# A change to a kernel

A Trainium2 kernel in raw Bass. Each change is traced through the code before it is run; then its result is given, and at the end why.

## The inputs

From the reference program:

~~~python
kernel_name = 'mk_vit_tower_postln_d1_tok_img768_r4_0e045a'
~~~

The reference program's inputs, by name, type and shape:

~~~text
x: float32 [64, 3, 224, 224]
L0_tok_W: float32 [192, 768]
L0_attn_log_slope: float32 [12]
L0_attn_Wq: float32 [192, 192]
L0_attn_Wk: float32 [192, 192]
L0_attn_Wv: float32 [192, 192]
L0_attn_Wo: float32 [192, 192]
L0_attn_Wg1: float32 [192, 16]
L0_attn_Wg2: float32 [16, 192]
L0_attn_ln_w: float32 [192]
L0_attn_ln_b: float32 [192]
L0_ffn_slots: float32 [64, 192]
L0_ffn_scale: float32 [64]
L0_ffn_fc1_weight: float32 [64, 192, 768]
L0_ffn_fc1_bias: float32 [64, 768]
L0_ffn_fc2_weight: float32 [64, 768, 192]
L0_ffn_fc2_bias: float32 [64, 192]
L0_ffn_norm_weight: float32 [192]
~~~

## The kernel

This version passes the check below. Parts that the changes do not touch are left out, as marked.

~~~python
from contextlib import ExitStack
import concourse.bass as bass
from concourse import mybir
F32 = mybir.dt.float32
F32R = mybir.dt.float32r
ALU = mybir.AluOpType
ACT = mybir.ActivationFunctionType
AX = mybir.AxisListType.X
NB, C_IN, IMG, PATCH = 64, 3, 224, 16
GRID = IMG // PATCH
TOK = GRID * GRID
T = TOK // 2
PT = 2 * TOK
NP = NB // 2
D = 192
KP = PATCH * PATCH * C_IN // 128
G = D // 2
H = 12
HD = D // H
HG = H // 2
RANK = 16
ZL, ZT = 32, 64
ZK = ZT + RANK
S = 64
F = 768
FH = F // 2
FJ = F // 128
NU = S // 2
RING = 6
TURNS, REST = NU // RING, NU % RING
# ... lines 31 to 46 stand in the diff
    comb_dram = nc.dram_tensor("comb_dram", [NP, 128, TOK], F32, kind="Internal").ap()
    y2_dram = nc.dram_tensor("y2_dram", [S, 2, NP, D], F32, kind="Internal").ap()
    y2_rows = y2_dram.rearrange("(u s) a p d -> u (s a p) d", s=2)
    out_v = out.rearrange("b t d -> (b t) d").rearrange("(p x m) d -> p m x d", x=4, m=T)
    with ExitStack() as ctx:
        def sb(name, shape):
            return ctx.enter_context(nc.sbuf_tensor(name, shape, F32))
        def sem(name):
            return ctx.enter_context(nc.semaphore(name))
        ps = ctx.enter_context(nc.psum_tensor("ps", [128, 8, BANK], F32))
        yT = sb("yT", [G, 2, S, NB])
        ident = sb("ident", [128, 128])
        b2 = sb("b2", [128, D])
        region_at = nc.sbuf_base
        assert region_at % 32 == 0, region_at
        fence = sb("fence", [128, REGION])
        def placer(at):
            at = [at]
            def place(name, shape, dtype=F32):
                size = 4
                for n in shape[1:]:
                    size *= n
                t = nc.alloc_sbuf_tensor_at(name, shape, dtype, offset=at[0])
                at[0] += -(-size // 32) * 32
                assert at[0] <= region_at + 4 * fence.shape[1], (name, at[0] - region_at)
                return t
            return place
        place = placer(region_at)
        x_sb = place("x_sb", [128, KP, PT])
        xh, xl = place("xh", [128, KP, PT], F32R), place("xl", [128, KP, PT], F32R)
        wh, wl = place("wh", [128, KP, D], F32R), place("wl", [128, KP, D], F32R)
        wqh, wql = place("wqh", [G, 2, D + RANK], F32R), place("wql", [G, 2, D + RANK], F32R)
        wkh, wkl = place("wkh", [G, 2, D], F32R), place("wkl", [G, 2, D], F32R)
# ... lines 80 to 99 stand in the diff
        dist, steps = place("dist", [T, T]), place("steps", [G, T])
        place = placer(region_at)
        w1v, w2v = [], []
        for n in range(RING):
            w1v.append(place(f"w1v{n}", [128, 2, 2, F]))
            w2v.append(place(f"w2v{n}", [128, 2, FJ, D]))
        hg = place("hg", [128, F])
        hgT = place("hgT", [128, FJ, 128])
        y2st = place("y2st", [128, 2, D])
        ybuf = place("ybuf", [G + 1, 2, 2, 2, NB])
        place = placer(region_at)
        y2r = place("y2r", [128, NP, D])
        place = placer(region_at + REST * 4 * (4 * F + 2 * FJ * D))
        cbuf, h2r = place("cbuf", [128, DEEP, TOK]), place("h2r", [T, DEEP, 4, D])
        y2b = place("y2b", [128, DEEP, D])
        res, o_sb = place("res", [T, DEEP, 4, D]), place("o_sb", [T, DEEP, 4, D])
        og = sb("og", [G, 2, PT])
        hb = sb("hb", [T, 4, D])
        t2 = sb("t2", [T, 4, D])
        tok = t2
        h2 = sb("h2", [T, 4, D])
        xn = sb("xn", [T, 4, D])
# ... lines 122 to 128 stand in the diff
        qdec = sb("qdec", [G, 2, T])
        lnw, lnb, nw = sb("lnw", [T, D]), sb("lnb", [T, D]), sb("nw", [T, D])
        slst = sb("slst", [S, 4])
        st1, mv1 = sb("st1", [T, 4, 6]), sb("mv1", [T, 4, 2])
        st2, mv2 = sb("st2", [T, 4, 6]), sb("mv2", [T, 4, 2])
        rstd1, rstd2, rr, ms = (sb(n, [T, 4]) for n in ("rstd1", "rstd2", "rr", "ms"))
        ss, nrm, invn = (sb(n, [T, 4]) for n in ("ss", "nrm", "invn"))
        expo = sb("expo", [128, 4, 4])
        ve = sb("ve", [128, 3 + DEEP, 4])
        Ls, Es, Dn = sb("Ls", [128, TOK]), sb("Es", [128, TOK]), sb("Dn", [128, TOK])
        lmx, lneg, lsum, lrec = (sb(n, [128, 1]) for n in ("lmx", "lneg", "lsum", "lrec"))
        DT = sb("DT", [T, 2, 128])
        Lc, Ec, Cn = (sb(n, [T, 4, S]) for n in ("Lc", "Ec", "Cn"))
        cmx, csum, crec = (sb(n, [T, 4]) for n in ("cmx", "csum", "crec"))
        ysb = sb("ysb", [128, D])
        warm = sb("warm", [1, 2])
        cst = sb("cst", [128, TOK])
        st3, mv3 = sb("st3", [T, DEEP, 4, 6]), sb("mv3", [T, DEEP, 4, 2])
        rstd3, nb3 = sb("rstd3", [T, DEEP, 4]), sb("nb3", [T, DEEP, 4])
        first_loaded, gst_zeroed = sem("first_loaded"), sem("gst_zeroed")
        loaded, ident_st, mask_st, dist_st = sem("loaded"), sem("ident_st"), sem("mask_st"), sem("dist_st")
        expo_st = sem("expo_st")
        zeroed, dec_exp, dec_rdy = sem("zeroed"), sem("dec_exp"), sem("dec_rdy")
        wo_halved, ones_rdy = sem("wo_halved"), sem("ones_rdy")
        sl_st, slT_mm, slT_sb = sem("sl_st"), sem("slT_mm"), sem("slT_sb")
        x_loaded = sem("x_loaded")
        hT_mm, hT_sb = sem("hT_mm"), sem("hT_sb")
# ... lines 156 to 170 stand in the diff
        pv_mm, og_sb = sem("pv_mm"), sem("og_sb")
        wo_mm = sem("wo_mm")
        mv1_rdy, rstd1_rdy = sem("mv1_rdy"), sem("rstd1_rdy")
        t1_rdy, t2_rdy = sem("t1_rdy"), sem("t2_rdy")
        mv2_rdy, rstd2_rdy = sem("mv2_rdy"), sem("rstd2_rdy")
        ms_rdy, rr_rdy = sem("ms_rdy"), sem("rr_rdy")
        ve1_rdy, ve2_rdy, ve3_rdy, ve4_rdy = (sem(n) for n in ("ve1_rdy", "ve2_rdy", "ve3_rdy", "ve4_rdy"))
        h2_rdy, xn_rdy, ss_rdy = sem("h2_rdy"), sem("xn_rdy"), sem("ss_rdy")
# ... lines 179 to 199 left out
        def phase1(eng, step):
# ... lines 201 to 203 left out
            with eng.Fori(3, NP - 1) as i:
                step(i, True, True, True, True, True)
            step(NP - 1, True, True, True, True, False)
            step(NP, False, True, True, True, False)
            step(NP + 1, False, False, True, True, False)
# ... lines 209 to 216 left out
        def phase3(eng, step):
            for n in range(DEEP):
                step(n, n, 0)
            with eng.Fori(1, NP // DEEP) as w:
# ... lines 221 to 226 left out
        def _(sp):
            first = [(slope[:, :], log_slope.partition_broadcast(T)), (rslope[:, :], row_slope), (wst[:, :, :], W)]
            assert len(first) == N_FIRST
            loads = [
                (wqst[:, :, 0:D], Wq), (wqst[:, :, D:D + RANK], Wg1), (wkst[:, :, :], Wk), (wv[:, :, :], Wv),
                (lnb[:, :], ln_b.partition_broadcast(T)), (wo[:, :, :], Wo), (lnw[:, :], ln_w.partition_broadcast(T)),
                (nw[:, :], norm_w.partition_broadcast(T)), (sl[:, :], slots), (slst[:, 3:4], scale),
                (b2[0:S, :], fc2b), (b2[S:128, :], fc2b),
            ] + [(gst[r:r + RANK, :], Wg2) for r in (0, ZL, ZT)]
            assert len(loads) == N_LOADS
            for dst, src in first:
                sp.dma_start(dst, src).then_inc(first_loaded, 16)
            sp.dma_start(x_sb[:, :, :], xT[0]).then_inc(x_loaded, 16)
            sp.wait_ge(gst_zeroed, 1)
            for dst, src in loads:
                sp.dma_start(dst, src).then_inc(loaded, 16)
            def load_weights(u, n):
                sp.dma_start(w1v[n][0:G + 1], fc1[u]).then_inc(w_loaded[n], 16)
                sp.dma_start(w2v[n][:, :, :, :], fc2[u]).then_inc(w_loaded[n], 16)
            def store_h2(j):
                sp.wait_ge(h2_rdy, 4 * j + 4)
                sp.dma_start(h2_dram[j], h2[:, :, :]).then_inc(h2_stored, 16)
            def store_comb(j):
                sp.wait_ge(cb_sb, j + 1)
                sp.dma_start(comb_dram[j], cst[:, :]).then_inc(comb_stored, 16)
            def load_x(i):
                sp.wait_ge(xl_rdy, KP * i)
                sp.dma_start(x_sb[:, :, :], xT[i]).then_inc(x_loaded, 16)
            load_x(1)
            def step(i, c, d):
                if c:
                    store_h2(i - 1)
                load_x(i + 2)
# ... lines 260 to 265 stand in the diff
            store_h2(NP - 3)
# ... lines 267 to 285 stand in the diff
                sp.dma_start(cbuf[:, n], comb_dram[p]).then_inc(cbuf_loaded[n], 16)
            def load_h2(p, n):
                sp.dma_start(h2r[:, n], h2_dram[p]).then_inc(h2r_loaded[n], 16)
            def slot_step(u, n, more):
                sp.wait_ge(y2st_rdy, u + 1)
                sp.dma_start(y2_rows[u], y2st[:, n % 2, :]).then_inc(y2_stored[n % 2], 16)
                if more:
                    load_weights(u + RING, n)
            with sp.Fori(0, TURNS - 1) as v:
# ... lines 295 to 298 left out
            sp.wait_ge(h2_stored, 16 * NP)
            sp.wait_ge(comb_stored, 16 * NP)
# ... lines 301 to 305 left out
            for par in range(2):
                sp.wait_ge(y2_stored[par], 16 * NU // 2)
            for n in range(DEEP):
                c = slice(n * NP // DEEP, (n + 1) * NP // DEEP)
                for a in range(2):
                    sp.dma_start(y2r[64 * a:64 * a + 64, c, :], y2_dram[:, a, c, :]).then_inc(y2r_loaded[n], 16)
            with sp.Fori(0, NP // DEEP - 1) as w:
                for n in range(DEEP):
                    p = DEEP * w + n
                    sp.wait_ge(cmb_mm, p + 1)
                    load_comb(p + DEEP, n)
                    sp.wait_ge(res_rdy, p + 1)
                    load_h2(p + DEEP, n)
            for n in range(DEEP):
                sp.wait_ge(out_stored[n], 16 * (NP // DEEP))
        @block.gpsimd
        def _(pool):
# ... lines 323 to 333 left out
            pool.wait_ge(mask_st, 1)
            pool.affine_select(out=mask[:, :], in_=mask[:, :], compare_op=ALU.is_ge, fill=0.0, base=0,
                               pattern=[[-HD, HG]], channel_multiplier=1).then_inc(mask_st, 1)
            pool.wait_ge(mask_st, 2)
            pool.affine_select(out=mask[:, :], in_=mask[:, :], compare_op=ALU.is_ge, fill=0.0, base=HD - 1,
                               pattern=[[HD, HG]], channel_multiplier=-1).then_inc(mask_st, 1)
            pool.wait_ge(dist_st, 3)
            pool.tensor_scalar(dist[:, :], dist[:, :], 0.0, None, ALU.max).then_inc(dist_st, 1)
            def split_x(i, chunks):
                for k in chunks:
                    pool.wait_ge(xh_rdy, 2 * i + k // (KP // 2) + 1)
                    pool.tensor_tensor(xl[:, k], x_sb[:, k], xh[:, k].bitcast(F32), ALU.subtract)\
                        .then_inc(xl_rdy, 1)
            split_x(0, range(KP))
            pool.wait_ge(dec_exp, H)
            pool.affine_select(out=dec[:, :, :], in_=dec[:, :, :], compare_op=ALU.is_ge, fill=0.0, base=0,
                               pattern=[[0, H], [1, T]], channel_multiplier=-1).then_inc(dec_rdy, 1)
            pool.wait_ge(sl_st, 1)
            pool.wait_ge(expo_st, 4)
            pool.tensor_tensor(slst[:, 1:2], slst[:, 0:1], expo[0:S, 1, 0:1], ALU.pow).then_inc(sl_st, 1)
            pool.wait_ge(sl_st, 2)
            pool.tensor_scalar(slst[:, 1:2], slst[:, 1:2], EPS, None, ALU.max).then_inc(sl_st, 1)
            def step(i, a, c, d, d_before, more):
                if c:
                    first_norm(i - 1)
                if d and not a:
                    dispatch_shift(i - 2)
# ... lines 361 to 384 stand in the diff
                    second_norm(i - 1)
                if d and a:
                    dispatch_shift(i - 2)
                if c:
                    square_norm(i - 1)
                if d and a:
                    dispatch_weights(i - 2)
                if more:
                    split_x(i + 1, range(KP // 2))
                if d and a:
                    combine_weights(i - 2)
                if more:
# ... lines 397 to 405 stand in the diff
                    pool.wait_ge(mv1_rdy, 4 * j + 2 * x + 2)
                    pool.tensor_tensor(ve[0:T, 0, c], mv1[:, c, 1], expo[0:T, 3, c], ALU.add).then_inc(ve1_rdy, 1)
                    pool.wait_ge(ve1_rdy, 2 * j + x + 1)
                    pool.tensor_tensor(rstd1[:, c], ve[0:T, 0, c], expo[0:T, 0, c], ALU.pow).then_inc(rstd1_rdy, 1)
            def second_norm(j):
                pool.wait_ge(mv2_rdy, 4 * j + 4)
                pool.tensor_tensor(ve[0:T, 1], mv2[:, :, 1], expo[0:T, 3], ALU.add).then_inc(ve2_rdy, 1)
                pool.wait_ge(ve2_rdy, j + 1)
                pool.tensor_tensor(rstd2[:, :], ve[0:T, 1], expo[0:T, 0], ALU.pow).then_inc(rstd2_rdy, 1)
            def square_norm(j):
                pool.wait_ge(rstd2_rdy, j + 1)
                pool.tensor_tensor(ms[:, :], mv2[:, :, 1], rstd2[:, :], ALU.mult).then_inc(ms_rdy, 1)
                pool.wait_ge(ms_rdy, 2 * j + 1)
                pool.tensor_tensor(ms[:, :], ms[:, :], rstd2[:, :], ALU.mult).then_inc(ms_rdy, 1)
# ... lines 420 to 423 left out
            def tokens(j):
# ... lines 425 to 427 left out
                for t in range(4):
                    pool.tensor_tensor(tok[0:T, t], xn[0:T, t], invn[:, t:t + 1].to_broadcast([T, D]), ALU.mult)\
                        .then_inc(tok_rdy, 1)
            def dispatch_shift(j):
                pool.wait_ge(lmx_rdy, j + 1)
                pool.tensor_tensor(lneg[:, :], lmx[:, :], expo[:, 2, 0:1], ALU.mult).then_inc(lneg_rdy, 1)
            def dispatch_weights(j):
                pool.wait_ge(lrec_rdy, j + 1)
                pool.tensor_tensor(Dn[:, :], Es[:, :], lrec[:, 0:1].to_broadcast([128, TOK]), ALU.mult).then_inc(Dn_rdy, 1)
            def combine_weights(j):
                pool.wait_ge(crec_rdy, j + 1)
                pool.tensor_tensor(Cn[:, :, :], Ec[:, :, :], crec[:, :].unsqueeze(2).to_broadcast([T, 4, S]),
                                   ALU.mult).then_inc(Cn_rdy, 1)
            phase1(pool, step)
            pool.wait_ge(yT_sb, 2 * NP)
            def slot_step(u, n, v):
                if not (isinstance(u, int) and u < 2):
                    pool.wait_ge(fc1_mm, u - 1)
                src = yT[:, :, :, :].rearrange("p k (u s) b -> p k u s b", s=2)
                pool.tensor_copy(ybuf[0:G, n % 2], src[:, :, u]).then_inc(ybuf_rdy, 1)
# ... lines 448 to 460 left out
            with pool.Fori(0, NP // DEEP - 1) as w:
# ... lines 462 to 466 left out
            for n in range(DEEP):
                out_rstd(NP - DEEP + n, n)
        @block.scalar
        def _(act):
            act.wait_ge(first_loaded, 16 * N_FIRST)
            act.wait_ge(dist_st, 4)
            for h in range(H):
                act.activation(dec[:, h, :], dist[:, :], ACT.Exp, scale=slope[:, h:h + 1]).then_inc(dec_exp, 1)
# ... lines 475 to 481 stand in the diff
            def round_x(i, k):
                act.wait_ge(x_loaded, 16 * i + 16)
                c = slice(k * KP // 2, (k + 1) * KP // 2)
                act.activation(xh[:, c], x_sb[:, c], ACT.Copy).then_inc(xh_rdy, 1)
            for k in range(2):
                round_x(0, k)
            def step(i, a, c, d, d_before, more):
                if a:
                    act.wait_ge(hT_mm, 2 * i + 1)
                    act.activation(hT[:, 0], ps[0:G, 0, 0:PT], ACT.Copy).then_inc(hT_sb, 1)
                    act.wait_ge(hT_sb, 2 * i + 1)
                    act.activation(hTh[:, 0], hT[:, 0], ACT.Copy).then_inc(hTh_rdy, 1)
                if d:
                    act.wait_ge(tokT_mm, i - 1)
                    act.activation(tokT[:, :, :], ps[0:G, 5:7, 0:PT], ACT.Copy).then_inc(tokT_sb, 1)
                if a:
                    act.wait_ge(hT_mm, 2 * i + 2)
                    act.activation(hT[:, 1], ps[0:G, 1, 0:PT], ACT.Copy).then_inc(hT_sb, 1)
                    act.wait_ge(hT_sb, 2 * i + 2)
                    act.activation(hTh[:, 1], hT[:, 1], ACT.Copy).then_inc(hTh_rdy, 1)
                    use_table(ACT.Silu)
# ... lines 503 to 528 stand in the diff
                if more:
                    round_x(i + 1, 0)
                if a:
                    if c:
                        act.wait_ge(og_sb, 2 * i)
                    for g in range(2):
                        act.wait_ge(g_mm, 2 * i + g + 1)
                        act.activation(gt[:, g], ps[0:G, g, 0:PT], ACT.Tanh, scale=0.5).then_inc(g_sb, 1)
                if d:
# ... lines 538 to 550 left out
            def dispatch(j, d_before):
                act.wait_ge(dt_mm, j + 1)
                act.activation(DT[:, :, :], ps[0:T, 1, 0:256].rearrange("p (c s) -> p c s", c=2),
                               ACT.Copy).then_inc(DT_sb, 1)
                act.wait_ge(y_mm, j + 1)
                act.activation(ysb[:, :], ps[:, 7, 0:D], ACT.Copy).then_inc(y_sb, 1)
                if d_before:
                    act.wait_ge(comb_stored, 16 * j)
                act.wait_ge(cb_mm, j + 1)
                act.activation(cst[:, :], ps[:, 4, 0:TOK], ACT.Copy).then_inc(cb_sb, 1)
                act.wait_ge(yT_mm, j + 1)
                for k in range(2):
# ... lines 563 to 572 stand in the diff
                act.activation(hg[:, :].rearrange("p (x f) -> p x f", x=2), ps[:, 0:2, 0:FH], ACT.Gelu)\
                    .then_inc(gelu_rdy, 1)
            phase2(act, slot_step)
            def out_step(p, n, w):
                act.wait_ge(nb3_rdy, p + 1)
                act.wait_ge(rstd3_rdy, p + 1)
                if not at_start(w):
                    act.wait_ge(out_stored[n], 16 * w)
                for t in range(4):
                    act.activation(o_sb[:, n, t], res[:, n, t], ACT.Identity,
                                   bias=nb3[:, n, t:t + 1], scale=rstd3[:, n, t:t + 1]).then_inc(o_rdy, 1)
# ... lines 584 to 586 left out
        @block.vector
        def _(dve):
            dve.memset(ident[:, :], 0.0).then_inc(ident_st, 1)
            dve.memset(mask[:, :], 1.0).then_inc(mask_st, 1)
            for n, e in enumerate((-0.5, 0.5, -1.0, EPS)):
                dve.memset(expo[:, n], e).then_inc(expo_st, 1)
            dve.memset(gst[:, :], 0.0).then_inc(gst_zeroed, 1)
            dve.memset(warm[:, :], 0.0).then_inc(zeroed, 1)
            dve.memset(vpad[:, :, :], 0.0).then_inc(zeroed, 1)
            dve.wait_ge(zeroed, 2)
            dve.tensor_copy(zs[:, :].rearrange("p (a n) -> p a n", a=2), vpad[0:ZK, 0:2, 0:TOK]).then_inc(zeroed, 1)
            dve.wait_ge(first_loaded, 16 * N_FIRST)
            dve.tensor_copy(wh[:, :, :], wst[:, :, :]).then_inc(w_split, 1)
            dve.wait_ge(w_split, 1)
            dve.tensor_tensor(wl[:, :, :], wst[:, :, :], wh[:, :, :].bitcast(F32), ALU.subtract).then_inc(w_split, 1)
            dve.wait_ge(loaded, 16 * N_LOADS)
            dve.tensor_copy(wqh[:, :, :], wqst[:, :, :]).then_inc(w_split, 1)
            dve.tensor_copy(wkh[:, :, :], wkst[:, :, :]).then_inc(w_split, 1)
            dve.tensor_copy(gw[:, :], gst[:, :]).then_inc(w_split, 1)
            dve.wait_ge(w_split, 5)
            dve.tensor_tensor(wql[:, :, :], wqst[:, :, :], wqh[:, :, :].bitcast(F32), ALU.subtract).then_inc(w_split, 1)
            dve.tensor_tensor(wkl[:, :, :], wkst[:, :, :], wkh[:, :, :].bitcast(F32), ALU.subtract).then_inc(w_split, 1)
            low = slice(ZT, ZK)
            dve.tensor_tensor(gw[low, :], gst[low, :], gw[low, :].bitcast(F32), ALU.subtract).then_inc(w_split, 1)
            dve.tensor_scalar(wo[0:G], wo[0:G], 0.5, None, ALU.mult).then_inc(wo_halved, 1)
            dve.tensor_tensor_reduce(out=slq[:, :], in0=sl[:, :], in1=sl[:, :], scale=1.0, scalar=0.0,
                                     op0=ALU.mult, op1=ALU.add, accum_out=slst[:, 0:1]).then_inc(sl_st, 1)
            dve.wait_ge(sl_st, 3)
            dve.reciprocal(slst[:, 2:3], slst[:, 1:2]).then_inc(sl_st, 1)
            dve.wait_ge(sl_st, 4)
            dve.tensor_scalar(slq[:, :], sl[:, :], slst[:, 2:3], slst[:, 3:4], ALU.mult, ALU.mult)\
                .then_inc(sl_st, 1)
            dve.wait_ge(slT_mm, 1)
# ... lines 620 to 625 stand in the diff
                dve.wait_ge(wo_mm, 2 * j + x + 1)
                for t in (2 * x, 2 * x + 1):
                    dve.bn_stats(st1[:, t, :], ps[0:T, 2 + x, (t % 2) * D:(t % 2) * D + D])
            def first_norm(j, x, d):
                statistics(j, x)
                dve.drain()
                for t in (2 * x, 2 * x + 1):
                    dve.bn_aggr(mv1[:, t, :], st1[:, t, :]).then_inc(mv1_rdy, 1)
                if d:
                    dve.wait_ge(tokT_mm, j)
                for t in (2 * x, 2 * x + 1):
                    dve.wait_ge(mv1_rdy, 4 * j + t + 1)
                    dve.scalar_tensor_tensor(t2[0:T, t], ps[0:T, 2 + x, (t % 2) * D:(t % 2) * D + D],
                                             mv1[:, t, 0:1], lnw[:, :], ALU.subtract, ALU.mult)\
                        .then_inc(t1_rdy, 1)
            def residual(j, x):
                dve.wait_ge(rstd1_rdy, 2 * j + x + 1)
                for t in (2 * x, 2 * x + 1):
                    dve.wait_ge(t1_rdy, 4 * j + t + 1)
                    dve.scalar_tensor_tensor(t2[0:T, t], t2[0:T, t], rstd1[:, t:t + 1], hb[0:T, t],
                                             ALU.mult, ALU.add).then_inc(t2_rdy, 1)
# ... lines 647 to 653 left out
            def second_norm(j):
# ... lines 655 to 658 left out
                for t in range(4):
                    dve.tensor_scalar(h2[0:T, t], t2[0:T, t], mv2[:, t, 0:1], rstd2[:, t:t + 1],
                                      ALU.subtract, ALU.mult).then_inc(h2_rdy, 1)
            def slot_tokens(j, d):
# ... lines 663 to 665 left out
                for t in range(4):
                    dve.wait_ge(h2_rdy, 4 * j + t + 1)
                    dve.scalar_tensor_tensor(xn[0:T, t], h2[0:T, t], rr[:, t:t + 1], nw[:, :],
                                             ALU.mult, ALU.mult).then_inc(xn_rdy, 1)
                for t in range(4):
                    dve.wait_ge(xn_rdy, 4 * j + t + 1)
                    dve.tensor_tensor_reduce(out=tok[0:T, t], in0=xn[0:T, t], in1=xn[0:T, t], scale=1.0,
                                             scalar=0.0, op0=ALU.mult, op1=ALU.add,
# ... lines 674 to 698 stand in the diff
                dve.scalar_tensor_tensor(og[:, g], gt[:, g], 1.0, ps[0:G, 5 + g, 0:PT],
                                         ALU.add, ALU.mult).then_inc(og_sb, 1)
            def maxima(j):
                dve.wait_ge(Ls_rdy, j + 1)
                dve.reduce_max(lmx[:, :], Ls[:, :], AX).then_inc(lmx_rdy, 1)
                dve.wait_ge(lt_mm, j + 1)
                lt = ps[0:T, 7, 256:512].rearrange("p (x s) -> p x s", s=S)
                dve.reduce_max(cmx[:, :], lt, AX).then_inc(cmx_rdy, 1)
                dve.wait_ge(cmx_rdy, j + 1)
                dve.tensor_tensor(Lc[:, :, :], lt, cmx[:, :].unsqueeze(2).to_broadcast([T, 4, S]),
                                  ALU.subtract).then_inc(Lc_rdy, 1)
            def sums(j):
# ... lines 711 to 713 left out
                dve.reduce_sum(csum[:, :], Ec[:, :, :], AX).then_inc(csum_rdy, 1)
                dve.wait_ge(csum_rdy, j + 1)
                dve.reciprocal(crec[:, :], csum[:, :]).then_inc(crec_rdy, 1)
            def low_h(i, g):
                dve.wait_ge(hTh_rdy, 2 * i + g + 1)
                dve.tensor_tensor(hTl[:, g], hT[:, g], hTh[:, g].bitcast(F32), ALU.subtract).then_inc(hTl_rdy, 1)
            def step(i, a, c, d, d_before, more):
# ... lines 721 to 734 left out
                    residual_statistics(i - 1, 0)
                    if not a:
                        residual_statistics(i - 1, 1)
                if a:
                    low_h(i, 1)
                    if c:
                        first_norm(i - 1, 1, d)
                    dve.wait_ge(q_mm, 2 * i + 2)
# ... lines 743 to 751 stand in the diff
                    dve.tensor_tensor(hb[:, :, :].rearrange("p (x t) d -> p x t d", x=2),
# ... lines 753 to 769 stand in the diff
                                      mask[:, :].unsqueeze(1).unsqueeze(3).to_broadcast([G, 4, HG, HD]),
# ... lines 771 to 777 stand in the diff
                    decay(i, 2)
                if d and a:
                    sums(i - 2)
                if c:
                    second_norm(i - 1)
                if a:
                    decay(i, 3)
                    gated(i, 0)
# ... lines 786 to 790 left out
            dve.wait_ge(yT_mm, NP)
# ... lines 792 to 819 left out
            def shift(p, n):
                dve.wait_ge(rstd3_rdy, p + 1)
                dve.scalar_tensor_tensor(nb3[:, n], mv3[:, n, :, 0], -1.0, rstd3[:, n],
                                         ALU.mult, ALU.mult).then_inc(nb3_rdy, 1)
            phase3(dve, out_step)
            shift(NP - 1, DEEP - 1)
        @block.tensor
        def _(pe):
            pe.wait_ge(w_split, 2)
            def product(out, hi, lo, x_hi, x_lo, start, stop):
                pe.matmul(out, hi, x_lo, start=start, stop=False)
                pe.matmul(out, lo, x_hi, start=False, stop=False)
                return pe.matmul(out, hi, x_hi, start=False, stop=stop)
            def project(i, g, hi, lo, done, more=0):
                for k in range(2):
                    pe.wait_ge(hTl_rdy, 2 * i + k + 1)
                    c = slice(g * G, (g + 1) * G + more)
                    mm = product(ps[0:G + more, g, 0:PT], hi[:, k, c], lo[:, k, c], hTh[:, k], hTl[:, k],
                                 k == 0, k == 1)
                mm.then_inc(done, 1)
            def gate(i):
                pe.wait_ge(k_sb, 2 * i + 2)
                pe.wait_ge(zh_rdy, 2 * i + 2)
                pe.wait_ge(zl_rdy, i + 1)
                for g in range(2):
                    pe.matmul(ps[0:G, g, 0:PT], gw[:, g * G:(g + 1) * G], zs[:, :], start=True, stop=True)\
                        .then_inc(g_mm, 1)
            def slots_turned():
                pe.wait_ge(ident_st, 2)
                pe.wait_ge(sl_st, 5)
# ... lines 850 to 859 left out
            def embed(i, g, c):
                if c:
                    pe.wait_ge(g_sb, 2 * i - 1 + g)
                for k in range(KP):
                    if g == 0:
                        pe.wait_ge(xl_rdy, KP * i + k + 1)
                    c = slice(g * G, (g + 1) * G)
                    mm = product(ps[0:G, g, 0:PT], wh[:, k, c], wl[:, k, c], xh[:, k], xl[:, k],
                                 k == 0, k == KP - 1)
# ... lines 869 to 895 stand in the diff
                for a in range(2):
                    for g in range(2):
                        mm = pe.transpose(ps[0:T, 5, a * D + g * G:a * D + (g + 1) * G],
                                          kT[:, g, a * TOK:a * TOK + T], ident[0:G, 0:G])
                mm.then_inc(kt_mm, 1)
            def states(i):
                pe.wait_ge(kts_rdy, i + 1)
                pe.wait_ge(v_sb, 2 * i + 2)
                for g, a in ORDER:
                    v = vpad[:, 2 * a].rearrange("p (j q d) -> p j q d", q=4, d=HD)
                    mm = pe.matmul(ps[0:G, 6, (2 * g + a) * G:(2 * g + a + 1) * G]
                                   .rearrange("p (j q d) -> p j q d", q=2, d=HD),
                                   kts[:, a, g * G:(g + 1) * G], v[:, 3 * g:3 * g + 3, 0:4:3, :],
                                   start=True, stop=True)
                mm.then_inc(s_mm, 1)
            def values(i, k):
# ... lines 912 to 918 stand in the diff
                    for odd in range(2):
# ... lines 920 to 926 stand in the diff
                            mm = pe.matmul(out[b], state[:, 2 * g + a, 32 * b:32 * b + 32], qd[:, g, a],
                                           start=False, stop=True)
                mm.then_inc(pv_mm, 1)
            def slot_inputs_turned(j):
                pe.wait_ge(y_sb, j + 1)
                for k in range(2):
                    mm = pe.transpose(ps[0:G, 7, 128 * k:128 * k + 128], ysb[:, k * G:(k + 1) * G], ident[:, :])
                mm.then_inc(yT_mm, 1)
# ... lines 935 to 946 left out
            def logits(j):
                pe.wait_ge(tokT_sb, j + 1)
                for k in range(2):
                    for a in range(2):
                        mm = pe.matmul(ps[64 * a:64 * a + 64, 7, 0:TOK], slT[:, k, :],
                                       tokT[0:G, k, a * TOK:(a + 1) * TOK], start=(k == 0), stop=(k == 1))
# ... lines 953 to 971 left out
            def step(i, a, c, d, d_before, more):
# ... lines 973 to 984 left out
                if a:
# ... lines 986 to 1001 left out
                    project(i, 1, wqh, wql, q_mm, more=RANK)
                    for g in range(2):
                        pe.wait_ge(q_sb, 2 * i + g + 1)
                        if g == 1:
                            pe.wait_ge(z_sb, i + 1)
                        project(i, g, wkh, wkl, k_mm)
                    for t in range(4):
# ... lines 1009 to 1014 left out
                        for k in range(2):
                            mm = pe.matmul(ps[0:T, 4 + 3 * (t // 2), (t % 2) * D:(t % 2) * D + D],
                                           hT[:, k, t * T:(t + 1) * T], wv[:, k], start=(k == 0), stop=(k == 1))
# ... lines 1018 to 1021 left out
                if d:
                    if a:
                        pe.wait_ge(v_sb, 2 * i + 2)
# ... lines 1025 to 1054 left out
            pe.wait_ge(cb_sb, NP)
# ... lines 1056 to 1103 left out
def kernel(**inputs):
# ... lines 1105 to 1108 left out
    x = g["x"].reshape(NP, 2, C_IN, GRID, PATCH, GRID, PATCH).transpose(0, 4, 6, 2, 1, 3, 5)
    arrays = {
        "xT": x.reshape(NP, KP, 128, PT).transpose(0, 2, 1, 3),
        "W": g["L0_tok_W"].T.reshape(KP, 128, D).transpose(1, 0, 2),
# ... lines 1113 to 1116 left out
        "Wg1": g["L0_attn_Wg1"].reshape(2, G, RANK).transpose(1, 0, 2),
# ... lines 1118 to 1123 left out
        "scale": g["L0_ffn_scale"].reshape(S, 1),
# ... lines 1125 to 1137 left out
    out = nc.dram_tensor("out", [NB, TOK, D], F32, kind="ExternalOutput").ap()
# ... lines 1139 to 1141 left out
~~~

## The check

Each version is built for the chip and then run in the instruction-level simulator with its race detector on. The run must end, and the outputs must be finite and agree with the reference within bounds. A version can fail by a data race, a semaphore race, a deadlock, NaN or inf, wrong values, a read of memory that it has not written, or a refusal by the build. The simulator fills memory that was never written with NaN and refuses most reads of bytes that still belong to an earlier tile.

## Change 1, to the kernel above

~~~diff
--- before.py
+++ after.py
@@ -31,16 +31,12 @@
 assert RING % 2 == 0 and REST % 2 == 0
 DEEP = 4
 REGION = 36240
-QM_AT = 4 * (3 * KP * PT + 2 * KP * D + 2 * 2 * (2 * D + RANK) + 9 * 2 * PT)
+STAGE_AT = 4 * 24640
 BANK = 512
 EPS = 1e-5
 ORDER = [(0, 0), (0, 1), (1, 0), (1, 1)]
-UH = HG // 2
-LOW = 2
-EARLY = (3, 2)
-UNIT = [(0, 0), (UH, 0), (0, 1), (UH, 1)]
-UNITS = len(UNIT)
-SC_BANKS = 3
+PAIRS = HG // 2
+SC_AT = 2
 def vit_tower(nc, xT, W, Wq, Wk, Wv, Wo, Wg1, Wg2, log_slope, row_slope, ln_w, ln_b, slots, scale, fc1, fc2, fc2b,
               norm_w, out):
     h2_dram = nc.dram_tensor("h2_dram", [NP, T, 4, D], F32, kind="Internal").ap()
@@ -80,20 +76,17 @@
         hT = place("hT", [G, 2, PT])
         hTh, hTl = place("hTh", [G, 2, PT], F32R), place("hTl", [G, 2, PT], F32R)
         kT = place("kT", [G, 2, PT])
-        kh, kl = place("kh", [G, 2, PT], F32R), place("kl", [G, 2, PT], F32R)
-        qT, ql = place("qT", [G, 2, PT]), place("ql", [G, 2, PT])
-        qh = place("qh", [G, 2, PT], F32R)
-        qmh, qml = place("qmh", [G, 2, HG, PT], F32R), place("qml", [G, 2, HG, PT], F32R)
-        qd = place("qd", [G, 2, 2, T])
+        qm = place("qm", [G, 2, 2, PT])
+        zt, zs, gw = place("zt", [RANK, PT]), place("zs", [ZK, PT], F32R), place("gw", [ZK, D], F32R)
+        kts = place("kts", [T, 2, D])
+        wv = place("wv", [G, 2, D])
+        qs, qd = place("qs", [G, 2, 2, T]), place("qd", [G, 2, 2, T])
+        state = place("state", [G, 4, G])
         vpad = place("vpad", [T, 4, H * 32])
         dec = place("dec", [T, H, T])
         gt = place("gt", [G, 2, PT])
-        zt, zs, gw = place("zt", [RANK, PT]), place("zs", [ZK, PT], F32R), place("gw", [ZK, D], F32R)
-        kts = place("kts", [T, 2, D])
-        state = place("state", [G, 4, G])
-        wv = place("wv", [G, 2, D])
-        p_sb = place("p_sb", [T, 2, UNITS, UH * T])
-        place = placer(region_at + QM_AT)
+        p_sb = place("p_sb", [T, 2, 2, HG * T])
+        place = placer(region_at + STAGE_AT)
         wst = place("wst", [128, KP, D])
         wqst, wkst, gst = place("wqst", [G, 2, D + RANK]), place("wkst", [G, 2, D]), place("gst", [ZK, D])
         sl, slq = place("sl", [S, D]), place("slq", [S, D])
@@ -122,7 +115,7 @@
         tokT = sb("tokT", [G, 2, PT])
         wo = sb("wo", [G, 2, D])
         slT = sb("slT", [G, 2, S])
-        mask = sb("mask", [G, HG])
+        mask, parity = sb("mask", [G, HG]), sb("parity", [G, 2])
         slope, rslope = sb("slope", [T, H]), sb("rslope", [G, 2])
         left = sb("left", [T, 1])
         kdec = sb("kdec", [T, H])
@@ -156,15 +149,12 @@
         xh_rdy, xl_rdy = sem("xh_rdy"), sem("xl_rdy")
         hTh_rdy, hTl_rdy = sem("hTh_rdy"), sem("hTl_rdy")
         k_mm, k_sb = sem("k_mm"), sem("k_sb")
-        kh_rdy, kl_rdy = sem("kh_rdy"), sem("kl_rdy")
-        qh_rdy, ql_rdy, qd_rdy = sem("qh_rdy"), sem("ql_rdy"), sem("qd_rdy")
+        qd_rdy, parity_rdy = sem("qd_rdy"), sem("parity_rdy")
         kt_mm, kts_rdy, s_mm, s_sb = sem("kt_mm"), sem("kts_rdy"), sem("s_mm"), sem("s_sb")
         w_split, tables = sem("w_split"), sem("tables")
         z_sb, zh_rdy, zl_rdy = sem("z_sb"), sem("zh_rdy"), sem("zl_rdy")
         g_mm, g_sb = sem("g_mm"), sem("g_sb")
         q_mm, q_sb = sem("q_mm"), sem("q_sb")
-        qmh_rdy, dqmh_rdy = sem("qmh_rdy"), sem("dqmh_rdy")
-        qml_rdy, qml1_rdy = sem("qml_rdy"), sem("qml1_rdy")
         v_mm, v_sb = sem("v_mm"), sem("v_sb")
         ht_mm, hb_sb = sem("ht_mm"), sem("hb_sb")
         sc_mm, p_rdy = sem("sc_mm"), sem("p_rdy")
@@ -260,6 +250,8 @@
                 if d:
                     store_comb(i - 2)
             step(0, False, False)
+            sp.wait_ge(k_mm, 2)
+            load_weights(5, 5)
             step(1, True, False)
             with sp.Fori(2, NP - 2) as i:
                 step(i, True, True)
@@ -267,19 +259,17 @@
             store_comb(NP - 4)
             sp.wait_ge(hT_mm, 2 * NP)
             load_weights(0, 0)
-            sp.wait_ge(g_mm, 2 * NP)
+            sp.wait_ge(k_mm, 2 * NP)
             load_weights(1, 1)
             store_h2(NP - 2)
-            sp.wait_ge(sc_mm, 4 * UNITS * NP)
+            sp.wait_ge(sc_mm, 4 * NP)
             load_weights(2, 2)
             store_comb(NP - 3)
-            sp.wait_ge(qd_rdy, 2 * NP)
-            load_weights(3, 3)
-            load_weights(4, 4)
             store_comb(NP - 2)
             sp.wait_ge(pv_mm, 4 * NP)
+            load_weights(4, 4)
             sp.wait_ge(og_sb, 2 * NP)
-            load_weights(5, 5)
+            load_weights(3, 3)
             store_h2(NP - 1)
             store_comb(NP - 1)
             def load_comb(p, n):
@@ -361,24 +351,13 @@
                     dispatch_weights(i - 2)
                     combine_weights(i - 2)
                 if a:
-                    for g in range(2):
-                        pool.wait_ge(qh_rdy, 2 * i + g + 1)
-                        pool.tensor_tensor(ql[:, g], qT[:, g], qh[:, g].bitcast(F32), ALU.subtract)\
-                            .then_inc(ql_rdy, 1)
-                    low_keys(i, 0)
-                    pool.wait_ge(ql_rdy, 2 * i + 2)
-                    for m in range(LOW, HG):
-                        pool.tensor_tensor(qml[:, 1, m], ql[:, 1], mask[:, m:m + 1].to_broadcast([G, PT]), ALU.mult)\
-                            .then_inc(qml1_rdy, 1)
-                    low_keys(i, 1)
-                    pool.wait_ge(kl_rdy, 2 * i + 2)
                     pool.wait_ge(zh_rdy, 2 * i + 1)
                     pool.tensor_tensor(zs[ZL:ZL + RANK, :], zt[:, :], zs[0:RANK, :].bitcast(F32), ALU.subtract)\
                         .then_inc(zl_rdy, 1)
                     pool.wait_ge(zl_rdy, i + 1)
                     for g in range(2):
                         pool.wait_ge(q_sb, 2 * i + g + 1)
-                        pool.tensor_tensor(qd[:, g], qT[:, g].rearrange("p (a c m) -> p a c m", a=2, c=2)[:, :, 1],
+                        pool.tensor_tensor(qd[:, g], qs[:, g],
                                            qdec[:, g].unsqueeze(1).to_broadcast([G, 2, T]), ALU.mult)\
                             .then_inc(qd_rdy, 1)
                 if c:
@@ -397,9 +376,6 @@
                     split_x(i + 1, range(KP // 2, KP))
                 if c:
                     tokens(i - 1)
-            def low_keys(i, g):
-                pool.wait_ge(kh_rdy, 2 * i + g + 1)
-                pool.tensor_tensor(kl[:, g], kT[:, g], kh[:, g].bitcast(F32), ALU.subtract).then_inc(kl_rdy, 1)
             def first_norm(j):
                 for x in range(2):
                     c = slice(2 * x, 2 * x + 2)
@@ -475,7 +451,7 @@
             act.activation(kdec[:, :], slope[:, :], ACT.Exp, scale=left[:, 0:1]).then_inc(tables, 1)
             for g in range(2):
                 act.activation(qdec[:, g], steps[:, :], ACT.Exp, scale=rslope[:, g:g + 1]).then_inc(tables, 1)
-            act.wait_ge(mask_st, 3)
+            act.wait_ge(parity_rdy, 2)
             act.wait_ge(zeroed, 2)
             def use_table(func):
                 act.activation(warm[:, 1:2], warm[:, 0:1], func)
@@ -503,26 +479,21 @@
                 if a:
                     for g in range(2):
                         act.wait_ge(q_mm, 2 * i + g + 1)
-                        act.activation(qT[:, g], ps[0:G, g, 0:PT], ACT.Silu).then_inc(q_sb, 1)
-                    act.wait_ge(q_sb, 2 * i + 2)
-                    for g in range(2):
-                        act.activation(qh[:, g], qT[:, g], ACT.Copy).then_inc(qh_rdy, 1)
+                        act.activation(qm[:, g, 0], ps[0:G, g, 0:PT], ACT.Silu, scale=parity[:, 0:1])
+                        act.activation(qm[:, g, 1], ps[0:G, g, 0:PT], ACT.Silu, scale=parity[:, 1:2])
+                        second = ps[0:G, g, 0:PT].rearrange("p (a c m) -> p a c m", a=2, c=2)[:, :, 1]
+                        act.activation(qs[:, g], second, ACT.Silu).then_inc(q_sb, 1)
                     for g in range(2):
                         act.wait_ge(k_mm, 2 * i + g + 1)
                         act.activation(kT[:, g], ps[0:G, g, 0:PT], ACT.Silu).then_inc(k_sb, 1)
-                    act.wait_ge(k_sb, 2 * i + 2)
-                    act.activation(kh[:, 0], kT[:, 0], ACT.Copy).then_inc(kh_rdy, 1)
-                    masked_queries(0, range(EARLY[0], HG))
                     for g in range(2):
                         act.wait_ge(v_mm, 2 * i + g + 1)
                         dst = vpad[:, 2 * g:2 * g + 2].rearrange("p t (j q d) -> p (t j) q d", q=4, d=HD)
                         src = ps[0:T, 4 + 3 * g, 0:2 * D].rearrange("p (j q d) -> p j q d", q=2, d=HD)
                         act.activation(dst[:, :, 0:4:3, :], src, ACT.Silu).then_inc(v_sb, 1)
-                    act.activation(kh[:, 1], kT[:, 1], ACT.Copy).then_inc(kh_rdy, 1)
                     act.wait_ge(z_sb, i + 1)
                     for row in (0, ZT):
                         act.activation(zs[row:row + RANK, :], zt[:, :], ACT.Copy).then_inc(zh_rdy, 1)
-                    masked_queries(1, range(EARLY[1], HG))
                 if d:
                     act.wait_ge(lg_mm, i - 1)
                     act.activation(Ls[:, :], ps[:, 7, 0:TOK], ACT.Copy).then_inc(Ls_rdy, 1)
@@ -563,10 +534,6 @@
                     dst = yT[0:G, k].rearrange("x s (a p) -> x a s p", a=2)[:, :, :, j]
                     src = ps[0:G, 7, 128 * k:128 * k + 128].rearrange("x (a s) -> x a s", a=2)
                     act.activation(dst, src, ACT.Copy).then_inc(yT_sb, 1)
-            def masked_queries(g, heads):
-                for m in heads:
-                    last = act.activation(qmh[:, g, m], qT[:, g], ACT.Identity, scale=mask[:, m:m + 1])
-                last.then_inc(qmh_rdy, 1)
             phase1(act, step)
             def slot_step(u, n, v):
                 act.wait_ge(fc1_mm, u + 1)
@@ -620,6 +587,8 @@
             dve.tensor_copy(slT[:, :, :], ps[0:G, 7, 0:2 * S].rearrange("p (k s) -> p k s", k=2))\
                 .then_inc(slT_sb, 1)
             dve.wait_ge(mask_st, 3)
+            for b in range(2):
+                dve.reduce_sum(parity[:, b:b + 1], mask[:, b:HG:2], AX).then_inc(parity_rdy, 1)
             dve.wait_ge(dec_rdy, 1)
             dve.wait_ge(tables, 3)
             def statistics(j, x):
@@ -674,25 +643,16 @@
                                              accum_out=ss[:, t:t + 1]).then_inc(ss_rdy, 1)
                 dve.wait_ge(ss_rdy, 4 * j + 4)
                 dve.tensor_scalar(nrm[:, :], ss[:, :], EPS * EPS, None, ALU.max).then_inc(nrm_rdy, 1)
-            def decay(i, k, units=range(UNITS)):
+            def decay(i, k):
                 g, a = ORDER[k]
                 if k >= 2:
                     dve.wait_ge(pv_mm, 4 * i + k - 1)
-                for u in units:
-                    h0 = UNIT[u][0]
-                    dve.wait_ge(sc_mm, 4 * UNITS * i + UNITS * k + u + 1)
-                    src = ps[0:T, 2 + (UNITS * k + u) % SC_BANKS, 0:UH * T].rearrange("p (h n) -> p h n", h=UH)
-                    dst = p_sb[:, k % 2, u].rearrange("p (h n) -> p h n", h=UH)
-                    dve.tensor_tensor(dst, src, dec[:, g * HG + h0:g * HG + h0 + UH], ALU.mult).then_inc(p_rdy, 1)
-            def early_queries(i, g):
-                dve.wait_ge(qh_rdy, 2 * i + g + 1)
-                for m in range(EARLY[g]):
-                    last = dve.tensor_scalar(qmh[:, g, m], qh[:, g].bitcast(F32), mask[:, m:m + 1], None, ALU.mult)
-                last.then_inc(dqmh_rdy, 1)
-            def masked_queries(g, heads):
-                for m in heads:
-                    last = dve.tensor_scalar(qml[:, g, m], ql[:, g], mask[:, m:m + 1], None, ALU.mult)
-                last.then_inc(qml_rdy, 1)
+                dve.wait_ge(sc_mm, 4 * i + k + 1)
+                src = ps[0:T, SC_AT:SC_AT + PAIRS, 0:PT].rearrange("p r (c n) -> p r c n", c=2)
+                dst = p_sb[:, k % 2].rearrange("p c (r n) -> p r c n", r=PAIRS)
+                rate = dec[:, g * HG:(g + 1) * HG].rearrange("p (r b) n -> p r (b n)", b=2)
+                dve.tensor_tensor(dst, src, rate.unsqueeze(2).to_broadcast([T, PAIRS, 2, TOK]), ALU.mult)\
+                    .then_inc(p_rdy, 1)
             def gated(i, g):
                 dve.wait_ge(pv_mm, 4 * i + 2 * g + 2)
                 dve.wait_ge(g_sb, 2 * i + g + 1)
@@ -743,9 +703,6 @@
                     dve.tensor_copy(zt[:, :], ps[G:G + RANK, 1, 0:PT]).then_inc(z_sb, 1)
                     if c:
                         residual(i - 1, 1)
-                    early_queries(i, 0)
-                    dve.wait_ge(ql_rdy, 2 * i + 1)
-                    masked_queries(0, range(HG))
                     if c:
                         dve.wait_ge(t2_rdy, 4 * i)
                     dve.wait_ge(ht_mm, i + 1)
@@ -753,17 +710,13 @@
                                       ps[0:T, 5:7, 0:2 * D].rearrange("p x (t d) -> p x t d", t=2),
                                       lnb[:, :].unsqueeze(1).unsqueeze(1).to_broadcast([T, 2, 2, D]), ALU.add)\
                         .then_inc(hb_sb, 1)
-                    decay(i, 0, range(2))
-                    early_queries(i, 1)
+                    decay(i, 0)
                     dve.wait_ge(kt_mm, i + 1)
                     dve.tensor_tensor(kts[:, :, :].rearrange("p a (h d) -> p a h d", h=H),
                                       ps[0:T, 5, 0:2 * D].rearrange("p (a h d) -> p a h d", a=2, h=H),
                                       kdec[:, :].unsqueeze(1).unsqueeze(3).to_broadcast([T, 2, H, HD]),
                                       ALU.mult).then_inc(kts_rdy, 1)
-                    dve.wait_ge(ql_rdy, 2 * i + 2)
-                    masked_queries(1, range(LOW))
-                    decay(i, 0, range(2, UNITS))
-                    decay(i, 1, range(2))
+                    decay(i, 1)
                     dve.wait_ge(s_mm, i + 1)
                     dve.tensor_tensor(state[:, :, :].rearrange("p x (h d) -> p x h d", h=HG),
                                       ps[0:G, 6, 0:4 * G].rearrange("p (x h d) -> p x h d", x=4, h=HG),
@@ -771,7 +724,6 @@
                                       ALU.mult).then_inc(s_sb, 1)
                     if c:
                         residual_statistics(i - 1, 1)
-                    decay(i, 1, range(2, UNITS))
                 if d and a:
                     maxima(i - 2)
                 if a:
@@ -869,27 +821,20 @@
                 mm.then_inc(hT_mm, 1)
             def scores(i, k, c):
                 g, a = ORDER[k]
-                if k % 2 == 0:
-                    pe.wait_ge(kl_rdy, 2 * i + g + 1)
-                    pe.wait_ge(qmh_rdy, 2 * i + g + 1)
-                    pe.wait_ge(dqmh_rdy, 2 * i + g + 1)
-                    if g == 1:
-                        pe.wait_ge(qml1_rdy, (HG - LOW) * (i + 1))
-                    pe.wait_ge(qml_rdy, 2 * i + g + 1)
-                for u, (h0, mt) in enumerate(UNIT):
-                    unit = UNITS * k + u
-                    if unit >= SC_BANKS:
-                        pe.wait_ge(p_rdy, 4 * UNITS * i + unit - SC_BANKS + 1)
-                    elif unit < 2:
-                        if c:
-                            pe.wait_ge(t1_rdy, 4 * i)
-                    else:
-                        pe.wait_ge(v_sb, 2 * i + 1)
+                if k == 0:
+                    pe.wait_ge(k_sb, 2 * i + 2)
+                    pe.wait_ge(v_sb, 2 * i + 1)
+                    if c:
+                        pe.wait_ge(t1_rdy, 4 * i)
+                else:
+                    pe.wait_ge(p_rdy, 4 * i + k)
+                for mt in range(2):
                     n = slice(a * TOK + mt * T, a * TOK + mt * T + T)
-                    h = slice(h0, h0 + UH)
-                    product(ps[0:T, 2 + unit % SC_BANKS, 0:UH * T].rearrange("p (h n) -> p h n", h=UH),
-                            kh[:, g, n], kl[:, g, n], qmh[:, g, h, n], qml[:, g, h, n],
-                            True, True).then_inc(sc_mm, 1)
+                    for r in range(PAIRS):
+                        rows = slice(32 * r, 32 * r + 32)
+                        mm = pe.matmul(ps[0:T, SC_AT + r, mt * TOK:(mt + 1) * TOK].rearrange("p (b n) -> p b n", b=2),
+                                       kT[rows, g, n], qm[rows, g, :, n], start=True, stop=True)
+                mm.then_inc(sc_mm, 1)
             def keys_turned(i):
                 pe.wait_ge(k_sb, 2 * i + 2)
                 pe.wait_ge(hb_sb, i + 1)
@@ -912,7 +857,7 @@
                 g, a = ORDER[k]
                 pe.wait_ge(s_sb, i + 1)
                 pe.wait_ge(qd_rdy, 2 * i + g + 1)
-                pe.wait_ge(p_rdy, 4 * UNITS * i + UNITS * (k + 1))
+                pe.wait_ge(p_rdy, 4 * i + k + 1)
                 for mt in range(2):
                     out = [ps[32 * b:32 * b + 32, 5 + g, a * TOK + mt * T:a * TOK + mt * T + T]
                            for b in range(HG // 2)]
@@ -920,7 +865,7 @@
                         for b in range(HG // 2):
                             h = 2 * b + odd
                             mm = pe.matmul(out[b], vpad[:, 2 * a + mt, 32 * (g * HG + h):32 * (g * HG + h) + 32],
-                                           p_sb[:, k % 2, 2 * mt + h // UH, (h % UH) * T:(h % UH + 1) * T],
+                                           p_sb[:, k % 2, mt, h * T:(h + 1) * T],
                                            start=(odd == 0), stop=(odd == 1 and mt == 0))
                     if mt == 1:
                         for b in range(HG // 2):
~~~

### Trace

1. The diff, hunk by hunk.
- Constants: `STAGE_AT` replaces `QM_AT`; `PAIRS = 3` and `SC_AT = 2` replace the unit tables.
- Layout: `kh, kl, qT, ql, qh, qmh, qml` go; `qm`, `qs` come; `p_sb` is reshaped; the staging buffers start at float 24640.
- `parity` [G, 2] is added beside `mask`; semaphore `parity_rdy` is added and the query/key split semaphores go.
- SP: slot 5 loads after `k_mm` 2; slots 1, 2, 4, 3 load on `k_mm`, `sc_mm`, `pv_mm`, `og_sb`.
- Pool: the low-part work goes; `qd` reads `qs`.
- ScalarE: its prologue waits `parity_rdy` 2 in place of `mask_st` 3; it writes `qm`, `qs`.
- VectorE: two `reduce_sum` write `parity`; `decay` makes one multiply over banks 2 to 4.
- TensorE: `scores` makes 32-row matmuls from `kT` and `qm`; `values` reindexes `p_sb`.

2. Space, in floats. KP = 6, PT = 392, D = 192, G = 96. The part up to `wkl` ends at 10960. Then hT 11744, hTh/hTl 13312, kT 14096, qm 15664, zt 16056, zs 16448, gw 16640, kts 17024, wv 17408, qs 17800, qd 18192, state 18576, vpad 20112, dec 21288, gt 22072, p_sb 24424. `STAGE_AT` is 24640, so staging lies above all live buffers. It ends near 27376, below `REGION = 36240`. Space closes.

3. Weight slots. One slot is 3072 + 2304 = 5376 floats. Slot 5 begins at 26880 and covers the tail of `sl`, then `slq`, `dist` and `steps`. Does `k_mm` 2 follow their last reads? The projections wait `hTl_rdy`, which VectorE issues after `dve.wait_ge(slT_mm, 1)`, `dve.wait_ge(dec_rdy, 1)` and `dve.wait_ge(tables, 3)`. Those cover `slq`, `dist` and `steps`. Closed.

4. Slot 4 covers 21504 to 26880, so it overlaps `gt` from 21504 to 22072, while its load waits only `pv_mm` 4·NP. `gated(NP - 1, 1)` reads `gt[:, 1]` after that same count. Can the DMA start beside it? SP first passes `store_comb(NP - 2)`, which waits `cb_sb` NP-1. That count comes from step NP, after VectorE's step NP-1, and `maxima(NP - 2)` feeds it. The VectorE queue is FIFO, and the attention output product that reads `og` should precede it on TensorE as well. The exact TensorE lines are left out; nothing printed shows a race here.

5. Slot 2 covers 10752 to 16128, hence `zt` and 72 columns of `zs`. The last `zs` reader is `gate`, and its place against the last `scores` on TensorE is in lines left out. This stays open, and matters only if the kernel gets that far.

6. The new `parity` operand. `mask[:, b:HG:2]` is [96, 3]; its sum along X gives [96, 1], which is 1 on rows whose head has parity b. ScalarE reads it as a per-partition scale, a legal pointer operand. The writer is VectorE, and the first read is held by `act.wait_ge(parity_rdy, 2)`. The value is right. The remaining question is whether both increments can be reached.

7. VectorE before the increments, in order: the `tensor_tensor_reduce` takes `sl_st` to 1. Then come `dve.wait_ge(sl_st, 3)`, the reciprocal, `dve.wait_ge(sl_st, 4)`, the scale to 5, `dve.wait_ge(slT_mm, 1)`, the copy to `slT`, `dve.wait_ge(mask_st, 3)`, and only then the two `reduce_sum` lines. So `parity_rdy` needs `sl_st` to reach 3.

8. Who takes `sl_st` from 1 to 3? The Pool queue, with the `ALU.pow` and the `ALU.max` on `slst[:, 1:2]`. Pool's order before them is: masks, `dist`, then `split_x(0, range(KP))`, then `pool.wait_ge(dec_exp, H)`, the `dec` select, and then `pool.wait_ge(sl_st, 1)` and the power. So these two increments stand behind `split_x(0, ...)`.

9. `split_x(0, ...)` at k = 0 waits `xh_rdy >= 2 * 0 + 0 // 3 + 1 = 1`. The increments of `xh_rdy` are in `round_x` on ScalarE alone. The first calls are `for k in range(2): round_x(0, k)`.

10. ScalarE's order: waits for `first_loaded` and `dist_st`, 12 `dec` activations, `kdec`, two `qdec`, then `act.wait_ge(parity_rdy, 2)`, `act.wait_ge(zeroed, 2)`, the definitions, then `round_x(0, 0)`. The diff and the text below it show this stretch with no gap that could hold an earlier `round_x`. So `xh_rdy` is 0 while ScalarE stands at the `parity_rdy` wait.

11. Running the start by hand. ScalarE brings `dec_exp` to 12 and `tables` to 3, then stops with `parity_rdy` = 0. Pool finishes the mask (`mask_st` 3) and `dist_st` 4, then stops with `xh_rdy` = 0, needing 1. VectorE does the weight splits and brings `sl_st` to 1, then stops, needing 3. TensorE stands at the latest in `slots_turned` on `pe.wait_ge(sl_st, 5)`, or in `embed` on `xl_rdy`. Neither can move. SP's loads meet `xl_rdy` at 0 as well.

12. Can anything break the ring? `parity_rdy` has no other increment in the diff, `xh_rdy` has none outside `round_x`, and `sl_st` 2 and 3 are Pool's. In the earlier version ScalarE waited `mask_st` 3, which Pool gives before `split_x(0, ...)`, so the ring was absent there. The moved dependency closes it: ScalarE → VectorE → Pool → ScalarE. Each engine's own queue is in order, so no later instruction can slip ahead.

13. Remaining places, briefly. `scores` writes banks 2 to 4 with `mt * TOK` columns, 392 floats, within a bank. `decay` reads the same three banks as [98, 3, 2, 196], and `p_sb[:, k % 2]` splits to the same shape. `values` reads `p_sb[:, k % 2, mt, h * T:...]`, and h = 2r + b matches. The row tiles r = 0, 1, 2 write separate banks, which suits the rule on row tiles.

14. Weighing. The ring of step 12 holds on every schedule and is met in the prologue, before any token is embedded. The open ordering of step 5 comes only at the last image pair, so it is never reached. The forecast is a hang at the start, with ScalarE on `parity_rdy`, Pool on `xh_rdy` and VectorE on `sl_st`.

Verdict before the run: it deadlocks (chance of passing: 2 in 100).

### Result

The version deadlocked.

~~~text
DeadlockException: Deadlock detected!
simulate(): machine quiescent with 52 timeline(s) still parked — deadlock:
  core 0 I-129: parked on SemWait { wait: SyncWait { sync_type: semaphore, id: 119, ant_name: Some("xl_rdy"), wait_mode: sem_ge_imm, wait_value: Some(6), wait_reg: None }, receive_overhead_ns: 0 }
  core 0 I-1496: parked on SemWait { wait: SyncWait { sync_type: semaphore, id: 112, ant_name: Some("sl_st"), wait_mode: sem_ge_imm, wait_value: Some(3), wait_reg: None }, receive_overhead_ns: 7 }
  core 0 I-2382: parked on SemWait { wait: SyncWait { sync_type: semaphore, id: 119, ant_name: Some("xl_rdy"), wait_mode: sem_ge_imm, wait_value: Some(1), wait_reg: None }, receive_overhead_ns: 29 }
[cut]
~~~

## Trying a fix

Steps 10 to 12 found this ring. The printed lines agree: `sl_st` parked at 3 is VectorE, `xl_rdy` at 6 is SP and at 1 is TensorE; the list is cut. `parity_rdy` must become reachable before `dve.wait_ge(sl_st, 3)`, needing only `mask_st` 3.

~~~diff
--- before.py
+++ after.py
@@ -579,4 +579,7 @@
             dve.tensor_tensor_reduce(out=slq[:, :], in0=sl[:, :], in1=sl[:, :], scale=1.0, scalar=0.0,
                                      op0=ALU.mult, op1=ALU.add, accum_out=slst[:, 0:1]).then_inc(sl_st, 1)
+            dve.wait_ge(mask_st, 3)
+            for b in range(2):
+                dve.reduce_sum(parity[:, b:b + 1], mask[:, b:HG:2], AX).then_inc(parity_rdy, 1)
             dve.wait_ge(sl_st, 3)
             dve.reciprocal(slst[:, 2:3], slst[:, 1:2]).then_inc(sl_st, 1)
@@ -587,7 +590,4 @@
             dve.tensor_copy(slT[:, :, :], ps[0:G, 7, 0:2 * S].rearrange("p (k s) -> p k s", k=2))\
                 .then_inc(slT_sb, 1)
-            dve.wait_ge(mask_st, 3)
-            for b in range(2):
-                dve.reduce_sum(parity[:, b:b + 1], mask[:, b:HG:2], AX).then_inc(parity_rdy, 1)
             dve.wait_ge(dec_rdy, 1)
             dve.wait_ge(tables, 3)
~~~

Pool brings `mask_st` to 3 before `split_x(0, ...)`, so VectorE can give both `parity_rdy` counts, ScalarE reaches `round_x(0, 0)`, and Pool goes on to `sl_st` 3. The later reads of `mask` on VectorE still follow the moved wait. Space and counts stay the same. The main risk is the open order of step 5, the gate product reading `zs` against the load of slot 2, which the hang hid. Chance of passing: 77 in 100.

The patched version failed with a data race.

~~~text
RaceCondition: Serialization hazard (Pool instruction with Q7 core 2 writing SBUF partitions 32-47 then Pool instruction with Q7 core 0 writing SBUF partitions 32-47): the earlier instruction is Pool instruction #34 and engine Pool is only synchronized with Pool instructions through #33 when the current instruction issues; two Q7 cores both reading, or both writing, the same 16 SBUF partitions at the same time can corrupt data and hang the Pool engine (seen on trn2 hardware). Make the Pool engine wait for the earlier instruction's completion before it issues the current one.
Earlier instruction:
I-509 :  PL TensorTensor wait:S[ve1_rdy]>=2 out=[dt.float32@rstd1_set+2:[[4, 98], [1, 2]]] in=[dt.float32@ve_set+2:[[28, 98], [1, 2]], dt.float32@expo_set+2:[[16, 98], [1, 2]]] op=AluOpType.pow  update:S[rstd1_rdy]++1
Current instruction:
[cut]
~~~

### A second try, on top of the first

The run shows that the ring of the first message is gone and a fault that it hid now shows. Earlier instruction #34 is the `ALU.pow` of `first_norm` that updates `rstd1_rdy`; Pool is synchronized only through #33. Its output starts at partition 0, so core 2 writes 32-47. The current instruction is cut, but the next in the step is the subtraction into `zs[ZL:ZL + RANK, :]`, whose start at 32 makes it core 0's. Change 1 removed `low_keys` and `pool.wait_ge(kl_rdy, 2 * i + 2)`, which had stood between. The pow of `first_norm(i - 1)` at x = 1 brings `rstd1_rdy` to 2 * i, so that wait is needed before the subtraction. The change also took `g_mm` from SP; step 5's open `zs` order is closed by waiting it before slot 2.

~~~diff
--- before.py
+++ after.py
@@ -264,4 +264,5 @@
             store_h2(NP - 2)
             sp.wait_ge(sc_mm, 4 * NP)
+            sp.wait_ge(g_mm, 2 * NP)
             load_weights(2, 2)
             store_comb(NP - 3)
@@ -352,4 +353,6 @@
                     combine_weights(i - 2)
                 if a:
+                    if c:
+                        pool.wait_ge(rstd1_rdy, 2 * i)
                     pool.wait_ge(zh_rdy, 2 * i + 1)
                     pool.tensor_tensor(zs[ZL:ZL + RANK, :], zt[:, :], zs[0:RANK, :].bitcast(F32), ALU.subtract)\
~~~

Every earlier Pool instruction of the step has finished once `rstd1_rdy` is 2 * i, so from step 1 on core 0 meets no other core on partitions 32-47 there; step 0 has no `first_norm` and so no such count to wait for. The count is Pool's own and already issued, so it cannot hang. The `g_mm` count is reached without SP's later work, as in the kernel before the change. What remains is an ordering in left-out lines that the removed waits had also supplied. Chance of passing: 80 in 100.

The patched version passed the check.

The run confirms that the ring and the Pool hazard are gone in the check; the patched version was not run on a chip. It gives up any overlap of Pool's last `rstd1` power with the `zs` subtraction. The `g_mm` wait is a guess at `gate`'s place in left-out lines, no run tested it alone, and it may be needless order. Loading slot 4 after `og_sb` would also order step 4's `gt` plainly.

## Why change 1 failed

The case turns on in-order queues, read from the code: a wait must not stand ahead of work that its own count needs through other engines. Before the change ScalarE waited `mask_st` 3, which Pool raises before `split_x`. The hang page of the Trainium skill lists unsatisfiable waits as a cause, and these are plain semaphore waits, so a chip would hang too (not run).

The second fault has its own rule. In a Pool compute instruction the Q7 cores are counted from the operand's start partition, so different cores can serve the same 16 partitions in two instructions, and queue order does not hold them apart. The GPSIMD page of the Trainium skill says that consecutive Pool instructions are no barrier between cores. Before the change, the low-part work and its waits for Pool's own counts stood between these two instructions.

The trace in hindsight. Steps 7 to 12 decided the first result, and they hold. The second fault was missed: step 1 lists Pool's low-part work as gone, but no step asked what its waits had ordered on Pool itself.

The orders of steps 4 and 5 rested in part on left-out lines. The patched version puts a `g_mm` wait before slot 2, which closes step 5. It leaves the load of slot 4 as it was; step 4's chain through `cb_sb` likely orders it. The simulator pass shows that the check met no race there and settles nothing about a chip.

To carry over. When a wait is swapped for a semaphore raised by another engine, walk that engine's queue up to the increment and check that no wait there needs, directly or through other engines, something the waiting engine issues later. When work is removed from Pool, check also which of its waits had kept two Pool instructions with different start partitions apart.
